# A change to a kernel

A Trainium2 kernel in Tile for eight cores. Each change is traced through the code before it is run; then its result is given, and at the end why.

## The inputs

From the reference program:

~~~python
kernel_name = 'mk_sandwich_d1_jaxref_r8_a65bbf'
~~~

The reference program's inputs, by name, type and shape, before any split over the cores:

~~~text
L0_attn_x: bfloat16 [4, 512, 256]
L0_attn_Wq: bfloat16 [256, 256]
L0_attn_Wk: bfloat16 [256, 256]
L0_attn_Wv: bfloat16 [256, 256]
L0_attn_Wo: bfloat16 [256, 256]
L0_ffn_gate_w: bfloat16 [16, 256]
L0_ffn_expert_gate_up: bfloat16 [16, 352, 256]
L0_ffn_expert_down: bfloat16 [16, 256, 176]
L0_ffn_shared_gate_up: bfloat16 [1408, 256]
L0_ffn_shared_down: bfloat16 [256, 704]
L0_ffn_shared_gate_vec: bfloat16 [1, 256]
~~~

## The kernel

This version passes the check below. Parts that the changes do not touch are left out, as marked.

~~~python
import numpy as np
from concourse import mybir
import concourse.bass as bass
F16 = mybir.dt.float16
BF = mybir.dt.bfloat16
F32 = mybir.dt.float32
I32 = mybir.dt.int32
ACT = mybir.ActivationFunctionType
ALU = mybir.AluOpType
EPS = 1e-5
G8 = [list(range(8))]
NT = 28
def input_shard_spec():
    return {
        "L0_attn_x": (("core_a", "core_b"), None, None),
        "L0_ffn_expert_gate_up": (("core_a", "core_b", "hbm"), None, None),
        "L0_ffn_expert_down": (("core_a", "core_b", "hbm"), None, None),
    }
def _constants():
    ident = np.eye(128, dtype=np.float32)
    perm = np.zeros((128, 256), np.float32)
    for hd in range(8):
        for d in range(16):
            perm[16 * hd + d, 32 * hd + d] = 1.0
            if d % 2 == 0:
                perm[16 * hd + d + 1, 32 * hd + 16 + d] = -1.0
            else:
                perm[16 * hd + d - 1, 32 * hd + 16 + d] = 1.0
    r = np.arange(128)
# ... lines 30 to 41 left out
    for p in range(128):
        d = p % 32
        tab[p] = cos[:, d // 2] if d < 16 else sin[:, (d - 16) // 2]
    by_half = []
    for h in range(2):
# ... lines 47 to 50 left out
class _Plan:
    LAT = 0.17
    FREES = 30.0
    DUR_FREE = {"big": 3, "one": 1, "two": 1}
    def __init__(self):
        self.ops = []
    def add(self, eng, dur, fn, deps=(), alloc=None, free=None, at=0.0, bias=0.0):
        op = {"e": eng, "d": dur, "fn": fn, "deps": [d for d in deps if d is not None], "alloc": alloc, "free": free, "at": at, "b": bias, "i": len(self.ops)}
        self.ops.append(op)
        return op
    def order(self):
        ops = self.ops
        users = [[] for _ in ops]
        for o in ops:
            for d in o["deps"]:
                users[d["i"]].append(o)
        for o in reversed(ops):
            o["rank"] = o["d"] + o["b"] + max([u["rank"] + self.LAT for u in users[o["i"]]], default=0.0)
        busy = {}
        freed = {k: [0.0] * n for k, n in self.DUR_FREE.items()}
        taken = {k: 0 for k in self.DUR_FREE}
        left = list(ops)
        done = []
        while left:
            best = {}
            for o in left:
                if any("t1" not in d for d in o["deps"]):
                    continue
                t = max([o["at"], busy.get(o["e"], 0.0)] + [d["t1"] + (self.LAT if d["e"] != "P" or o["e"] != "P" else 0.0) for d in o["deps"]])
                k = o["alloc"]
                if k:
                    if taken[k] >= len(freed[k]):
                        continue
                    t = max(t, freed[k][taken[k]] + self.LAT)
                best.setdefault(o["e"], []).append((t, o))
            assert best, "no step can start"
            pick = None
            for e, c in best.items():
                t0 = min(t for t, _ in c)
                t, o = max(((t, o) for t, o in c if t <= t0 + 0.05), key=lambda x: (x[1]["rank"] + (self.FREES if x[1]["free"] else 0.0), -x[1]["i"]))
                if pick is None or t < pick[0]:
                    pick = (t, o)
            t, o = pick
            o["t0"], o["t1"] = t, t + o["d"]
            busy[o["e"]] = o["t1"]
            if o["alloc"]:
                taken[o["alloc"]] += 1
            if o["free"]:
                freed[o["free"]].append(o["t1"])
            left.remove(o)
            done.append(o)
        done.sort(key=lambda o: o["t0"])
        return done
def kernel(tc, ins, outs):
    nc = tc.nc
    ET = mybir.EngineType
    with tc.manual_schedule(engines={ET.PE, ET.Activation, ET.DVE}):
        _body(tc, nc, ins, outs)
SUM_LO, SUM_HI = 1e-25, 1e30
NEG = -3.0e38
def _body(tc, nc, ins, outs):
    ET = mybir.EngineType
    c1_np, c2_np, tab_np, hq_np = _constants()
    c1_d = nc.inline_tensor(c1_np, name="c1")
# ... lines 115 to 119 left out
    with tc.sbuf_pool(name="sb", bufs=1) as sb, tc.sbuf_pool(name="wk", bufs=3) as wk, \
            tc.psum_pool(name="ps", bufs=1) as ps:
        def big(name):
            return ps.tile([128, 2, 512], F32, name=name, tag="big", bufs=3)
        def one(name, tag="one"):
            return ps.tile([128, 512], F32, name=name, tag=tag, bufs=1)
        nc.scalar.preload_act_table_set("natural_log_exp_and_others")
        xt = [sb.tile([128, 2, 256], BF, name="xt%d" % t) for t in range(2)]
        c1 = sb.tile([128, 384], F16, name="c1")
        c2 = sb.tile([128, 216], F16, name="c2")
        tab = sb.tile([128, 512], F16, name="tab")
        wn = {nm: sb.tile([128, 2, 256], BF, name="w" + nm) for nm in ("k", "q", "v", "o")}
        def load_x(t):
            nc.sync.dma_start(out=xt[t][:], in_=x_d[0, 256 * t:256 * t + 256, :].rearrange("(j p) d -> p j d", p=128))
        def load_w(nm, eng):
            eng.dma_start(out=wn[nm][:], in_=ins["L0_attn_W" + nm].rearrange("(b p) i -> p b i", p=128))
# ... lines 136 to 142 left out
        warm = sb.tile([128, 512], BF, name="warm")
        nc.vector.memset(warm[:], 0.0)
        pid = nc.sync.partition_id()
        h = nc.sync.snap(pid % 2)
        hq = sb.tile([128, 320], F16, name="hq")
        nc.sync.dma_start(out=hq[:], in_=hq_d[bass.ds(h, 1)].rearrange("o p c -> (o p) c"))
        dve_h = nc.vector.snap(nc.vector.partition_id() % 2)
        cnt = sb.tile([128, 2], F32, name="cnt")
        onec = sb.tile([128, 1], F32, name="onec")
        flag = sb.tile([1, 1], I32, name="flag")
        an = [sb.tile([128, 16, 32], F16, name="an%d" % t) for t in range(2)]
        aT = [sb.tile([128, 4, 128], F16, name="aT%d" % t) for t in range(2)]
        wop = sb.tile([128, 2, 16, 32], BF, name="wop")
# ... lines 156 to 159 left out
        VA = [sb.tile([128, 2, 16, 32], F16, name="VA%d" % t) for t in range(2)]
        eps = sb.tile([128, 1], F32, name="eps")
        nc.gpsimd.memset(eps[:], EPS)
        nc.gpsimd.dma_start(out=c2[:], in_=c2_d[:, :])
        for t in range(2):
            nc.vector.memset(VA[t][:, :, :, 16:32], 0.0)
            nc.vector.memset(VA[t][:, :, :, 16:17], 1.0)
        gnat = sb.tile([88, 8, 256], BF, name="gnat")
        snat = sb.tile([88, 2, 256], BF, name="snat")
        dnat = sb.tile([128, 2, 2, 176], BF, name="dnat")
        sdnat = sb.tile([128, 2, 96], BF, name="sdnat")
        xq = sb.tile([128, 2, 256], BF, name="xq")
        gw = sb.tile([17, 256], BF, name="gw")
# ... lines 173 to 182 left out
        GS = sb.tile([128, 16, 4, 6], BF, name="GS")
        GA = [sb.tile([128, 16, 4, 11], BF, name="GA%d" % i) for i in range(2)]
        D = [sb.tile([128, 256], BF, name="D%d" % i) for i in range(4)]
        nc.gpsimd.memset(GS[:, 8:16, :, 5], 0.0)
        dre = sb.tile([128, 2, 22, 2, 8], BF, name="dre")
        perm = c1[:, 0:256]
        ident = c1[:, 256:384]
        fold = c2[:, 0:128]
        p88 = c2[0:88, 128:216]
        mask = hq[:, 256:320]
        T = {}
        pl = _Plan()
        add = pl.add
        GB = 25.0
        NSTIR = 0
        U = 1.0 / 2.0
        def pe(cols):
            return cols * U / 1000.0
        def wtile(shape, dt, name, bufs=3):
            return wk.tile(shape, dt, name=name, tag=name, bufs=bufs)
        kept = {}
        def ptile(shape, dt, name):
            if name not in kept:
                kept[name] = sb.tile(shape, dt, name=name)
            return kept[name]
        def rsqrt(var, key, dep):
            def s0():
                T[key, "v"] = ptile([128, 1], F32, "v_" + key)
                nc.vector.tensor_scalar(out=T[key, "v"][:], in0=var(), scalar1=EPS, scalar2=256.0, op0=ALU.add, op1=ALU.mult)
            def s1():
                T[key, 0] = ptile([128, 1], F32, "y0_" + key)
                nc.vector.tensor_scalar(out=T[key, 0][:].bitcast(I32), in0=T[key, "v"][:].bitcast(I32), scalar1=-0.5, scalar2=1597463007.0, op0=ALU.mult, op1=ALU.add)
            def sa(k):
                def f():
                    T[key, "a"] = ptile([128, 1], F32, "a%d_%s" % (k, key))
                    nc.vector.scalar_tensor_tensor(out=T[key, "a"][:], in0=T[key, k][:], scalar=T[key, "v"][:, 0:1], in1=T[key, k][:], op0=ALU.mult, op1=ALU.mult)
                return f
            def sy(k, c):
                def f():
                    T[key, k + 1] = ptile([128, 1], F32, "y%d_%s" % (k + 1, key))
                    nc.vector.scalar_tensor_tensor(out=T[key, k + 1][:], in0=T[key, "a"][:], scalar=c, in1=T[key, k][:], op0=ALU.subtract, op1=ALU.mult)
                return f
            o = add("V", 0.07, s0, [dep])
            o = add("V", 0.07, s1, [o])
            for k, c in ((0, 3.0), (1, 12.0)):
                o = add("V", 0.13, sa(k), [o])
                o = add("V", 0.07, sy(k, c), [o])
            return o
        def ln(src, key, deps):
            def s0():
                T[key, "bs"] = ptile([128, 6], F32, "bs_" + key)
                nc.vector.bn_stats(out=T[key, "bs"][:], in_=src())
            def s1():
                T[key, "mv"] = ptile([128, 2], F32, "mv_" + key)
                nc.vector.bn_aggr(out=T[key, "mv"][:], in_=T[key, "bs"][:])
            o = add("V", 0.335, s0, deps)
            o = add("V", 0.075, s1, [o])
            return rsqrt(lambda: T[key, "mv"][:, 1:2], key, o)
        xn = [sb.tile([128, 2, 256], F16, name="xn%d" % t) for t in range(2)]
        xnT = [sb.tile([128, 2, 256], F16, name="xnT%d" % t) for t in range(2)]
        wT = {nm: [sb.tile([128, 512], BF, name="wT%s%d" % (nm, i)) for i in range(2)] for nm in ("k", "q")}
        wvT = sb.tile([128, 2, 256], BF, name="wvT")
        KT = [[sb.tile([128, 2, 256], F16, name="KT%d%d" % (t, g)) for g in range(2)] for t in range(2)]
        QT = [sb.tile([128, 4, 128], F16, name="QT%d" % t) for t in range(2)]
        mv1 = [sb.tile([128, 2, 2], F32, name="mv1_%d" % t) for t in range(2)]
        QA = [sb.tile([128, 4, 128], F16, name="QA%d" % t) for t in range(2)]
        o_xnT = []
        for t in range(2):
            def stat(j, t=t):
                def f():
                    T["bsx", t, j] = wtile([128, 6], F32, "bs_x", 4)
                    nc.vector.bn_stats(out=T["bsx", t, j][:], in_=xt[t][:, j, :])
                return f
            def aggr(j, t=t):
                return lambda: nc.vector.bn_aggr(out=mv1[t][:, j, :], in_=T["bsx", t, j][:])
            def rs(t=t):
                lv = wtile([128, 2], F32, "lv", 2)
                nc.scalar.activation(out=lv[:], in_=mv1[t][:, :, 1], func=ACT.Ln, bias=eps[:, 0:1])
                T["rs", t] = wtile([128, 2], F32, "rsx", 2)
                nc.scalar.activation(out=T["rs", t][:], in_=lv[:], func=ACT.Exp, scale=-0.5)
            def app(j, t=t):
                return lambda: nc.vector.tensor_scalar(out=xn[t][:, j, :], in0=xt[t][:, j, :], scalar1=mv1[t][:, j, 0:1], scalar2=T["rs", t][:, j:j + 1],
                                                       op0=ALU.subtract, op1=ALU.mult)
            def xtr(t=t):
                T["xp", t] = big("xp")[:, 0, :].bitcast(F16)[:, 0:512].rearrange("p (a b) -> p a b", a=2)
                for jj in range(2):
                    for hh in range(2):
                        nc.tensor.transpose(T["xp", t][:, hh, 128 * jj:128 * jj + 128], xn[t][:, jj, 128 * hh:128 * hh + 128], ident)
            at = (2.4, 3.25)[t]
            st = [add("V", 0.335, stat(j), at=at) for j in range(2)]
            ag = [add("V", 0.075, aggr(j), [st[j]], bias=3.0) for j in range(2)]
            r = add("A", 0.45, rs, ag)
            ap = [add("V", 0.256, app(j), [r]) for j in range(2)]
            xp = add("P", pe(512), xtr, ap, alloc="big")
            o_xnT.append(add("V", 0.331, lambda t=t: nc.vector.tensor_copy(xnT[t][:], T["xp", t]), [xp], free="big"))
        o_wT = {}
        for nm in ("q", "k"):
            def mm(nm=nm):
                T["wp", nm] = big("wp")
                for ih in range(2):
                    for b in range(2):
                        nc.tensor.matmul(T["wp", nm][:, ih, 256 * b:256 * b + 256], lhsT=wn[nm][:, b, 128 * ih:128 * ih + 128], rhs=perm, start=True, stop=True)
            def cp(ih, nm=nm):
                return lambda: nc.scalar.copy(wT[nm][ih][:], T["wp", nm][:, ih, :])
            o = add("P", pe(1024), mm, at=(3.6 if nm == "q" else 4.0), alloc="big")
            c0 = add("A", 0.478, cp(0), [o])
            c1_ = add("A", 0.478, cp(1), [o, c0], free="big")
            o_wT[nm] = [c0, c1_]
        def wvm():
            T["wvp"] = one("wvp", "two")
            wvv = T["wvp"][:].bitcast(F16)
            for b in range(2):
                for ih in range(2):
                    nc.tensor.transpose(wvv[:, 256 * ih + 128 * b:256 * ih + 128 * b + 128], wn["v"][:, b, 128 * ih:128 * ih + 128].bitcast(F16), ident)
        o = add("P", pe(512), wvm, at=6.7, alloc="two", bias=30.0)
        o_wv = add("A", 0.478, lambda: nc.scalar.copy(wvT[:], T["wvp"][:].bitcast(BF)[:, 0:512].rearrange("p (a b) -> p a b", a=2)), [o], free="two")
        o_QT, o_KT, o_VA = [], [[], []], []
        def proj(nm, t):
            def half(hf_):
                def f():
                    if hf_ == 0:
                        T["pr", nm, t] = big(nm + "p")
                    for g in (2 * hf_, 2 * hf_ + 1):
                        for ih in range(2):
                            nc.tensor.matmul(T["pr", nm, t][:, g // 2, 256 * (g % 2):256 * (g % 2) + 256], lhsT=wT[nm][ih][:, 128 * g:128 * g + 128],
                                             rhs=xnT[t][:, ih, :], start=(ih == 0), stop=(ih == 1))
                return f
            a = add("P", pe(1024), half(0), o_wT[nm] + [o_xnT[t]], alloc="big")
            return add("P", pe(1024), half(1), [a])
        for t in range(2):
            def qmul(t=t):
                src = T["pr", "q", t][:].rearrange("p b (a c g) -> p g (b a) c", a=2, g=2)[:, bass.ds(dve_h, 1)].rearrange("p o a c -> p (o a) c")
                nc.vector.tensor_tensor(out=QA[t][:], in0=src, in1=hq[:, 128 * t:128 * t + 128].unsqueeze(1).to_broadcast([128, 4, 128]), op=ALU.mult)
            def qfold(t=t):
                T["qs", t] = one("qs")
                nc.tensor.matmul(T["qs", t][:], lhsT=fold, rhs=QA[t][:].rearrange("p a b -> p (a b)"), start=True, stop=True)
            def kmul(g, t=t):
                return lambda: nc.vector.tensor_tensor(out=KT[t][g][:], in0=T["pr", "k", t][:, g, :].rearrange("p (a c) -> p a c", a=2),
                                                       in1=tab[:, 256 * t:256 * t + 256].unsqueeze(1).to_broadcast([128, 2, 256]), op=ALU.mult)
            def vmm(t=t):
                T["vp", t] = one("vp")
                for j in range(2):
                    for ih in range(2):
                        nc.tensor.matmul(T["vp", t][:, 256 * j:256 * j + 256], lhsT=xnT[t][:, ih, 128 * j:128 * j + 128], rhs=wvT[:, ih, :], start=(ih == 0), stop=(ih == 1))
# ... lines 327 to 335 left out
        def shp():
            T["sp"] = one("sp_", "two")
            sv = T["sp"][:].bitcast(F16).rearrange("p (a b) -> p a b", a=2)
            for hh in range(2):
                for gu in range(2):
                    nc.tensor.transpose(sv[:, 0, 256 * hh + 88 * gu:256 * hh + 88 * gu + 88], snat[:, gu, 128 * hh:128 * hh + 128].bitcast(F16), ident[0:88, 0:88])
                nc.tensor.transpose(sv[0:96, 1, 128 * hh:128 * hh + 128], sdnat[:, hh, :].bitcast(F16), ident)
        def shc(hh):
            def f():
                ssrc = T["sp"][:].bitcast(BF).rearrange("p (a b) -> p a b", a=2)[:, 0, 256 * hh:256 * hh + 176].rearrange("p (g q) -> p g q", g=2)
                nc.vector.tensor_copy(GS[:, :, 2 * hh:2 * hh + 2, 0:5], ssrc[:, :, 0:80].rearrange("p g (m q) -> p q g m", m=5))
                nc.vector.tensor_copy(GS[:, 0:8, 2 * hh:2 * hh + 2, 5], ssrc[:, :, 80:88].rearrange("p g q -> p q g"))
            return f
        def shd():
            nc.vector.tensor_copy(D[3][0:96, :], T["sp"][:].bitcast(BF).rearrange("p (a b) -> p a b", a=2)[0:96, 1, 0:256])
# ... lines 351 to 354 left out
        def gph(hh):
            def f():
                T["gp", hh] = one("gp", "two")
                gv = T["gp", hh][:].bitcast(F16)
                for j in range(8):
                    nc.tensor.transpose(gv[:, 88 * j:88 * j + 88], gnat[:, j, 128 * hh:128 * hh + 128].bitcast(F16), p88)
            return f
        def gcp(grp, hh):
            def f():
                src = T["gp", hh][:].bitcast(BF)[:, 0:704].rearrange("p (j r e c) -> p r e j c", j=8, r=2, e=2)
                dst = GA[grp][:, :, 2 * hh:2 * hh + 2, :].rearrange("p (e j) g t -> p e j (g t)", e=2)
                nc.vector.tensor_copy(dst, src[:, grp])
            return f
# ... lines 368 to 373 left out
        def dcopy():
            for hh in range(2):
                nc.gpsimd.tensor_copy(dre[:, hh], dnat[:, hh].rearrange("p e (t j) -> p t e j", j=8))
        def dtr():
            T["dp"] = one("dp", "two")[:]
            dv = T["dp"].bitcast(F16)
            for gr in range(3):
                n = (128, 128, 96)[gr]
                for hh in range(2):
                    src = dre[:, hh].rearrange("p t e j -> p (t e j)")[:, 128 * gr:128 * gr + n].bitcast(F16)
                    nc.tensor.transpose(dv[0:n, 256 * gr + 128 * hh:256 * gr + 128 * hh + 128], src, ident)
            for hh in range(2):
                nc.tensor.transpose(dv[:, 768 + 32 * hh:768 + 32 * hh + 17], gw[:, 128 * hh:128 * hh + 128].bitcast(F16), ident[0:17, 0:17])
        def dcp(gr):
            n = (128, 128, 96)[gr]
            return lambda: nc.vector.tensor_copy(D[gr][0:n, :], T["dp"].bitcast(BF)[0:n, 256 * gr:256 * gr + 256])
        gwT = sb.tile([128, 2, 17], BF, name="gwT")
        o = add("G", 0.85, dcopy, at=6.4)
        o = add("P", pe(768), dtr, [o], alloc="two", bias=GB)
        def gwc():
            nc.vector.tensor_copy(gwT[:], T["dp"].bitcast(BF)[:, 768:832].rearrange("p (a b) -> p a b", a=2)[:, :, 0:17])
# ... lines 395 to 399 left out
        GSall = sb.tile([128, 8 * 16, 4, 6], BF, name="GSall")
        GAall = [sb.tile([128, 8 * 16, 4, 11], BF, name="GAall%d" % i) for i in range(2)]
        DS = sb.tile([128, 6, 256], BF, name="DS")
        DA = sb.tile([128, 8, 256], BF, name="DA")
        DB = sb.tile([128, 8, 256], BF, name="DB")
        DC = sb.tile([128, 6, 256], BF, name="DC")
        def send_weights():
            gpat = "R p c -> S p R c"
            dpat = "R (t p) f -> S (R p) t f"
            def gop(dst, src):
                return (dst[:].rearrange("p (r q) a t -> p r (q a t)", r=8), src[:].rearrange("p q a t -> p (q a t)"), gpat, dst)
            sends = [gop(GSall, GS), (DS[:], D[3][0:96, :], dpat, DS), gop(GAall[0], GA[0]), (DA[:], D[0][:], dpat, DA),
                     gop(GAall[1], GA[1]), (DB[:], D[1][:], dpat, DB), (DC[:], D[2][0:96, :], dpat, DC)]
            with tc.collective(replica_groups=G8, shared_outs=[s_[3][:] for s_ in sends], sems=7) as cc:
                incs = [cc.remote_dma_broadcast_einops(d, s_, remote_sem=cc.sems[i], repeat=pat, sizes={"p": 16} if pat is dpat else None) for i, (d, s_, pat, _) in enumerate(sends)]
                for i, s_ in enumerate(sends):
                    cc.wait_inc(cc.sems[i], incs[i], acquire=[s_[3][:]])
        nop = lambda: None
        x_GS = add("X", 2.1, nop, [o_GS])
# ... lines 419 to 425 left out
        def w_gu(t, k, hh):
            if t >= 22:
                return GSall[:, :, 2 * hh + k, t - 22]
            return GAall[t // 11][:, :, 2 * hh + k, t % 11]
        def w_d(t):
            if t >= 22:
                return DS[:, t - 22, :]
            return (DA, DB, DC)[t // 8][:, t % 8, :]
        def x_up(t):
            return x_GS if t >= 22 else (x_G0, x_G1)[t // 11]
        def x_down(t):
            return x_DS if t >= 22 else (x_DA, x_DB, x_DC)[t // 8]
        WoT = sb.tile([128, 4, 256], BF, name="WoT")
        def wpad():
            nc.gpsimd.tensor_copy(wop[:, :, :, 0:16], wn["o"][:].rearrange("p b (h d) -> p b h d", d=16))
        def wom():
            T["op"] = one("op_", "two")
            ov = T["op"][:].bitcast(F16)
            for b in range(2):
                for g in range(4):
                    nc.tensor.transpose(ov[:, 256 * g + 128 * b:256 * g + 128 * b + 128], wop[:, b, 4 * g:4 * g + 4, :].rearrange("p h d -> p (h d)").bitcast(F16), ident)
        def woc():
            nc.vector.tensor_copy(WoT[:].rearrange("p a b -> p (a b)"), T["op"][:].bitcast(BF))
        o = add("G", 0.85, wpad, at=7.3)
        o = add("P", 0.5, wom, [o], alloc="two", bias=10.0)
        o_wo = add("V", 0.66, woc, [o], free="two")
        NB = {0: (128, 64), 1: (128, 128, 128, 64)}
        W = {0: 192, 1: 448}
        def att_pair(t, i):
            g, pr = i // 2, i % 2
            def f():
                sx = T["sx", t, i] = big("sx")
                for kb in range(len(NB[t])):
                    n = NB[t][kb]
                    for j in range(2):
                        rows = slice(64 * pr + 32 * j, 64 * pr + 32 * j + 32)
                        nc.tensor.matmul(sx[:, j, 128 * kb:128 * kb + n], lhsT=KT[kb // 2][g // 2][rows, g % 2, 128 * (kb % 2):128 * (kb % 2) + 128], rhs=QT[t][rows, g, 128 - n:128],
                                         start=True, stop=True, tile_position=(64 * pr + 32 * j, 0))
            return f
        def att_exp(t, i):
            def f():
                px = T["px", t, i] = wtile([128, 2, W[t]], BF, "px%d" % t, 8)
                nc.scalar.activation(out=px[:], in_=T["sx", t, i][:, :, 0:W[t]], func=ACT.Exp)
            return f
        def att_mask(t, i):
            def f():
                px = T["px", t, i]
                vx = px[:, :, W[t] - 192:W[t]].rearrange("p i (a c) -> p i a c", c=64)[:, :, 0:3:2, :]
                nc.vector.tensor_tensor(out=vx, in0=vx, in1=mask.unsqueeze(1).unsqueeze(1).to_broadcast([128, 2, 2, 64]), op=ALU.mult)
            return f
        def att_pv(t, g):
            def f():
                if g == 0:
                    T["po", t] = one("po%d" % t)
                po = T["po", t]
                nb = len(NB[t])
                for kb in range(nb):
                    n = NB[t][kb]
                    for j in range(4):
                        hd = 4 * g + j
                        nc.tensor.matmul(po[32 * j:32 * j + 32, 128 * g + 128 - n:128 * g + 128], lhsT=VA[kb // 2][:, kb % 2, hd, :], rhs=T["px", t, hd // 2][:, j % 2, 128 * kb:128 * kb + n],
                                         start=(kb == 0), stop=(kb == nb - 1), skip_group_check=True, tile_position=(0, 32 * j))
            return f
        x1 = [sb.tile([128, 256], F32, name="x1_%d" % t) for t in range(2)]
        x1c = [sb.tile([128, 256], F32, name="x1c_%d" % t) for t in range(2)]
        xn2T = [sb.tile([128, 2, 128], F16, name="xn2T%d" % t) for t in range(2)]
        cwsg = [sb.tile([128, 2, 128], BF, name="cwsg%d" % t) for t in range(2)]
        o_x2, o_cw, o_x1c, o_po, o_exp, o_ok, o_res = [], [], [], [], [], [], {}
        def attention(t, prev):
            pvs = None
            for g in range(4):
                ms = []
                for i in (2 * g, 2 * g + 1):
                    deps = [o_QT[t], o_KT[0][g // 2]] + ([o_KT[1][g // 2]] if t else []) + [prev]
                    prev = add("P", (0.15, 0.35)[t], att_pair(t, i), deps, alloc="big", bias=(4.0, 0.0)[t])
                    e = add("A", (0.371, 0.798)[t], att_exp(t, i), [prev], free="big")
                    o_exp.append(e)
                    ms.append(add("V", 0.2, att_mask(t, i), [e]))
                pvs = add("P", (0.25, 0.5)[t], att_pv(t, g), ms + [o_VA[0]] + ([o_VA[1]] if t else []) + ([pvs] if pvs else []), alloc=(None if pvs else "one"))
            o_po.append(pvs)
            return prev
        def mid(t):
            key = "m%d" % t
            def n_1():
                T[key, "pT"] = wtile([128, 16, 32], F32, "pT", 2)
                nc.vector.transpose(out=T[key, "pT"][:].rearrange("p a b -> p (a b)"), in_=T["po", t][:])
            def n0():
                T[key, "rc"] = wtile([128, 16], F32, "rc", 2)
                nc.vector.reciprocal(out=T[key, "rc"][:], in_=T[key, "pT"][:, :, 16])
            def n1():
                nc.vector.tensor_tensor(out=an[t][:, :, 0:16], in0=T[key, "pT"][:, :, 0:16], in1=T[key, "rc"][:].unsqueeze(2).to_broadcast([128, 16, 16]), op=ALU.mult)
            def n4():
                nc.vector.transpose(out=aT[t][:].rearrange("p a b -> p (a b)"), in_=an[t][:].rearrange("p a b -> p (a b)"))
            def n2():
                T[key, "cl"] = wtile([128, 16], F32, "cl", 2)
                nc.vector.tensor_scalar(out=T[key, "cl"][:], in0=T[key, "pT"][:, :, 16], scalar1=SUM_LO, scalar2=SUM_HI, op0=ALU.max, op1=ALU.min)
            def n3():
                T[key, "eq"] = wtile([128, 16], F32, "eq", 2)
                nc.vector.scalar_tensor_tensor(out=T[key, "eq"][:], in0=T[key, "cl"][:], scalar=1.0, in1=T[key, "pT"][:, :, 16], op0=ALU.mult, op1=ALU.is_equal, accum_out=cnt[:, t:t + 1])
            o = ot = add("V", 0.66, n_1, [o_po[t]], free="one")
            o = add("V", 0.17, n0, [o])
            o = add("V", 0.335, n1, [o])
            o = add("V", 0.6, n4, [o])
            n = add("V", 0.1, n2, [ot])
            o_ok.append(add("V", 0.1, n3, [n]))
            return o
        def wo_ln(t, o):
            key = "m%d" % t
            first = len(pl.ops)
            def tr(src, name):
                def f():
                    T[key, name] = one("tp", "two")[:].bitcast(F16)
                    for kk in range(2):
                        nc.tensor.transpose(T[key, name][:, 128 * kk:128 * kk + 128], T[key, src][:, 128 * kk:128 * kk + 128], ident)
                return f
            def wo():
                T[key, "wo"] = one("wo", "two")
                for kk in range(4):
                    nc.tensor.matmul(T[key, "wo"][:, 0:256], lhsT=aT[t][:, kk, :], rhs=WoT[:, kk, :], start=(kk == 0), stop=(kk == 3))
            o = add("P", 0.85, wo, o + [o_wo], alloc="two", bias=(0.0, 12.0)[t])
            o = ln(lambda: T[key, "wo"][:, 0:256], "a" + key, [o])
            def res():
                nc.vector.scalar_tensor_tensor(out=x1[t][:], in0=T[key, "wo"][:, 0:256], scalar=T["a" + key, 2][:, 0:1], in1=xq[:, t, :], op0=ALU.mult, op1=ALU.add)
            o_res[t] = o = add("V", 0.396, res, [o], free="two")
            o = ln(lambda: x1[t][:], "b" + key, [o])
            def nrm():
                T[key, "xn2"] = ptile([128, 256], F16, "xn2_" + key)
                nc.vector.tensor_scalar(out=T[key, "xn2"][:], in0=x1[t][:], scalar1=T["b" + key, "mv"][:, 0:1], scalar2=T["b" + key, 2][:, 0:1], op0=ALU.subtract, op1=ALU.mult)
            o = add("V", 0.32, nrm, [o])
            o = add("P", pe(256), tr("xn2", "tp2"), [o], alloc="two")
            o = add("V", 0.2, lambda: nc.vector.tensor_copy(xn2T[t][:], T[key, "tp2"][:, 0:256].rearrange("p (a b) -> p a b", a=2)), [o], free="two")
            o_x2.append(o)
            def c0():
                T[key, "mr"] = ptile([128, 1], F32, "mr_" + key)
                nc.vector.tensor_tensor(out=T[key, "mr"][:], in0=T["a" + key, "mv"][:, 0:1], in1=T["a" + key, 2][:], op=ALU.mult)
            def c1f():
                nc.vector.tensor_scalar(out=x1c[t][:], in0=x1[t][:], scalar1=T[key, "mr"][:, 0:1], scalar2=None, op0=ALU.subtract)
            o = add("V", 0.07, c0, [o_res[t]])
            o_x1c.append(add("V", 0.263, c1f, [o]))
            return pl.ops[first:]
        def router(t, o):
            key = "m%d" % t
            def r0():
                T[key, "lg"] = one("lg", "two")
                for kk in range(2):
                    nc.tensor.matmul(T[key, "lg"][:, 0:17], lhsT=xn2T[t][:, kk, :], rhs=gwT[:, kk, :], start=(kk == 0), stop=(kk == 1))
            def r1():
                T[key, "l"] = wtile([128, 17], F32, "l", 2)
                nc.vector.tensor_copy(T[key, "l"][:], T[key, "lg"][:, 0:17])
            def r2():
                T[key, "m8"] = wtile([128, 8], F32, "m8", 2)
                nc.vector.max(out=T[key, "m8"][:], in_=T[key, "l"][:, 0:16])
            def r3():
                ls = T[key, "ls"] = wtile([128, 17], F32, "ls", 2)
                nc.vector.tensor_scalar(out=ls[:, 16:17], in0=T[key, "l"][:, 16:17], scalar1=-1.0, scalar2=None, op0=ALU.mult)
                nc.vector.tensor_scalar(out=ls[:, 0:16], in0=T[key, "l"][:, 0:16], scalar1=T[key, "m8"][:, 0:1], scalar2=None, op0=ALU.subtract)
            def r4():
                T[key, "e"] = wtile([128, 17], F32, "e", 2)
                nc.scalar.activation(out=T[key, "e"][:], in_=T[key, "ls"][:], func=ACT.Tanh, scale=0.5)
            def r5():
                m4 = T[key, "m4"] = wtile([128, 8], F32, "m4", 2)
                nc.vector.tensor_copy(m4[:, 0:4], T[key, "m8"][:, 0:4])
                nc.vector.memset(m4[:, 4:8], 3.0e38)
            def r6():
                T[key, "rl"] = wtile([128, 16], F32, "rl", 2)
                nc.vector.match_replace(out=T[key, "rl"][:], in_to_replace=T[key, "m4"][:], in_values=T[key, "l"][:, 0:16], imm_value=-3.0e38)
            def r7():
                T[key, "sel"] = wtile([128, 16], F32, "sel", 2)
                nc.vector.tensor_tensor(out=T[key, "sel"][:], in0=T[key, "rl"][:], in1=T[key, "l"][:, 0:16], op=ALU.not_equal)
            def r8():
                dn = T[key, "dn"] = wtile([128, 16], F32, "dn", 2)
                sg = T[key, "sg"] = wtile([128, 1], F32, "sg", 2)
                nc.vector.tensor_scalar(out=dn[:], in0=T[key, "e"][:, 0:16], scalar1=-1.0, scalar2=1.0, op0=ALU.mult, op1=ALU.add)
                nc.vector.tensor_scalar(out=sg[:], in0=T[key, "e"][:, 16:17], scalar1=-0.5, scalar2=0.5, op0=ALU.mult, op1=ALU.add)
            def r9():
                T[key, "rd"] = wtile([128, 16], F32, "rd", 2)
                nc.vector.reciprocal(out=T[key, "rd"][:], in_=T[key, "dn"][:])
            def r10():
                T[key, "ex"] = wtile([128, 16], F32, "ex", 2)
                nc.vector.scalar_tensor_tensor(out=T[key, "ex"][:], in0=T[key, "e"][:, 0:16], scalar=1.0, in1=T[key, "rd"][:], op0=ALU.add, op1=ALU.mult)
            def r11():
                T[key, "sgx"] = wtile([128, 128], F16, "sgx", 2)
                nc.vector.tensor_copy(T[key, "sgx"][:], T[key, "sg"][:].to_broadcast([128, 128]))
            def r12():
                T[key, "w"] = wtile([128, 16], F32, "w", 2)
                T[key, "sm"] = wtile([128, 1], F32, "sm", 2)
                nc.vector.scalar_tensor_tensor(out=T[key, "w"][:], in0=T[key, "sel"][:], scalar=1.0, in1=T[key, "ex"][:], op0=ALU.mult, op1=ALU.mult, accum_out=T[key, "sm"][:])
            def r13():
                T[key, "rr"] = wtile([128, 1], F32, "rr", 2)
                nc.vector.reciprocal(out=T[key, "rr"][:], in_=T[key, "sm"][:])
            def r14():
                T[key, "cwx"] = wtile([128, 128], F16, "cwx", 2)
                nc.vector.tensor_scalar(out=T[key, "cwx"][:].rearrange("p (e j) -> p e j", j=8), in0=T[key, "w"][:].unsqueeze(2).to_broadcast([128, 16, 8]),
                                        scalar1=T[key, "rr"][:, 0:1], scalar2=None, op0=ALU.mult)
            def r15():
                T[key, "cp"] = one("cp", "two")[:].bitcast(F16)
                nc.tensor.transpose(T[key, "cp"][:, 128:256], T[key, "sgx"][:], ident)
                nc.tensor.transpose(T[key, "cp"][:, 0:128], T[key, "cwx"][:], ident)
            o = add("P", 0.1, r0, o + [o_gw], alloc="two")
            o1 = add("V", 0.08, r1, [o], free="two")
            o2 = add("V", 0.085, r2, [o1])
            o = add("V", 0.2, r3, [o2])
            o4 = add("A", 0.108, r4, [o, o_exp[-1]])
            o5 = add("V", 0.14, r5, [o2])
            o5 = add("V", 0.085, r6, [o5])
            o5 = add("V", 0.085, r7, [o5])
            o8 = add("V", 0.145, r8, [o4])
            o = add("V", 0.17, r9, [o8])
            o = add("V", 0.085, r10, [o])
            o11 = add("V", 0.135, r11, [o8])
            o = add("V", 0.085, r12, [o, o5])
            o = add("V", 0.075, r13, [o])
            o = add("V", 0.196, r14, [o])
            o = add("P", 0.13, r15, [o, o11], alloc="two")
            o_cw.append(add("V", 0.2, lambda: nc.vector.tensor_copy(cwsg[t][:], T[key, "cp"][:, 0:256].rearrange("p (a b) -> p a b", a=2)), [o], free="two"))
        prev = attention(0, None)
        attention(1, prev)
        o_silu = add("A", 1.283, lambda: nc.scalar.preload_act_table_set("silu_and_others"), [o_exp[-1]], bias=30.0)
        n_0 = mid(0)
        n_1 = mid(1)
        steps = wo_ln(0, [n_0])
        def stir():
            w_ = big("stir")
            for b in range(2):
                nc.tensor.matmul(w_[:, b, :], lhsT=warm[:, 0:128], rhs=warm[:], start=True, stop=True)
        o = o_po[1]
        for _ in range(NSTIR):
            o = add("P", 0.5, stir, [o], alloc="big", free="big")
        def ck0():
            T["ck"] = one("ck", "two")
            for t in range(2):
                nc.tensor.matmul(T["ck"][0:1, 0:1], lhsT=cnt[:, t:t + 1], rhs=onec[:], start=(t == 0), stop=(t == 1))
        def ck1():
            nc.vector.tensor_scalar(out=flag[:], in0=T["ck"][0:1, 0:1], scalar1=-4096.0, scalar2=None, op0=ALU.add)
        o = add("P", 0.1, ck0, o_ok, alloc="two")
        o = add("V", 0.07, ck1, [o], free="two")
        def careful():
            nc.scalar.preload_act_table_set("natural_log_exp_and_others")
            M = sb.tile([128, 256], F32, name="M")
            mt = one("mt", "two")[:].bitcast(F16)
            nc.vector.memset(M[0:64, 128:256], NEG)
            nc.vector.memset(M[64:128, 0:128], 0.0)
            nc.tensor.transpose(mt[0:64, 0:128], mask, ident)
            nc.tensor.transpose(mt[64:128, 128:256], mask, ident, tile_position=(0, 64))
            for b in range(2):
                r, c = slice(64 * b, 64 * b + 64), slice(128 * b, 128 * b + 128)
                nc.vector.tensor_scalar(out=M[r, c], in0=mt[r, c], scalar1=-NEG, scalar2=NEG, op0=ALU.mult, op1=ALU.add)
            su = sb.tile([128, 2, 16], F32, name="su")
            mx = sb.tile([128, 2, 16], F32, name="mx")
            for t in range(2):
                nk = 256 * t + 256
                P = sb.tile([128, 16, nk], F16, name="P%d" % t, tag="P")
                for hd in range(16):
                    g, rows = hd // 4, slice(32 * (hd % 4), 32 * (hd % 4) + 32)
                    sc = one("sc")
                    for k in range(t + 1):
                        nc.tensor.matmul(sc[:, 256 * k:256 * k + 256], lhsT=QT[t][rows, g, :], rhs=KT[k][g // 2][rows, g % 2, :], start=True, stop=True, tile_position=(rows.start, 0))
                    sm = wtile([128, 512], F32, "c_s", 1)
                    if t:
                        nc.vector.tensor_copy(sm[:, 0:256], sc[:, 0:256])
                    nc.vector.tensor_tensor(out=sm[:, nk - 256:nk], in0=sc[:, nk - 256:nk], in1=M[:], op=ALU.add)
                    nc.vector.tensor_reduce(out=mx[:, t, hd:hd + 1], in_=sm[:, 0:nk], axis=mybir.AxisListType.X, op=ALU.max, negate=True)
                    nc.scalar.activation(out=P[:, hd, :], in_=sm[:, 0:nk], func=ACT.Exp, bias=mx[:, t, hd:hd + 1], accum_out=su[:, t, hd:hd + 1])
                nc.vector.reciprocal(out=su[:, t], in_=su[:, t])
                with tc.For_i(0, 16, iteration_sync="reg_based") as hd:
                    p1 = wtile([128, 512], F16, "c_p", 1)
                    nc.vector.tensor_copy(p1[:, 0:nk], P[:, bass.ds(hd, 1), :].rearrange("p o k -> p (o k)"))
                    v1 = wtile([128, 4, 16], F16, "c_v", 2)
                    for k in range(t + 1):
                        nc.vector.tensor_copy(v1[:, 2 * k:2 * k + 2, :], VA[k][:, :, bass.ds(hd, 1), 0:16].rearrange("p b o d -> p b (o d)"))
                    pt = one("pt", "two")[:].bitcast(F16)
                    for b in range(nk // 128):
                        nc.tensor.transpose(pt[:, 128 * b:128 * b + 128], p1[:, 128 * b:128 * b + 128], ident)
                    pT = wtile([128, 512], F16, "c_t", 1)
                    nc.vector.tensor_copy(pT[:, 0:nk], pt[:, 0:nk])
                    ov = one("ov", "two")
                    for b in range(nk // 128):
                        nc.tensor.matmul(ov[:, 0:16], lhsT=pT[:, 128 * b:128 * b + 128], rhs=v1[:, b, :], start=(b == 0), stop=(b == nk // 128 - 1))
                    s1 = wtile([128, 1], F32, "c_s1", 2)
                    nc.vector.tensor_copy(s1[:], su[:, t, bass.ds(hd, 1)])
                    dst = an[t][:, bass.ds(hd, 1), 0:16].rearrange("p o d -> p (o d)")
                    nc.vector.tensor_scalar(out=dst, in0=ov[:, 0:16], scalar1=s1[:, 0:1], scalar2=None, op0=ALU.mult)
            for t in range(2):
                at = one("c_at", "two")[:].bitcast(F16)
                for g in range(4):
                    nc.tensor.transpose(at[:, 128 * g:128 * g + 128], an[t][:, 4 * g:4 * g + 4, :].rearrange("p h d -> p (h d)"), ident)
                nc.vector.tensor_copy(aT[t][:].rearrange("p a b -> p (a b)"), at[:, 0:512])
            for s_ in steps:
                if s_.get("out"):
                    s_["fn"]()
            nc.scalar.preload_act_table_set("silu_and_others")
        def branch():
            v = nc.values_load(flag[0:1, 0:1], engines=mybir.ALL_ENGINES, skip_runtime_bounds_check_because="only compared with zero")
            with tc.If(v != 0, preferred_fallthrough_block=False):
                was = dict(T)
                careful()
                T.clear()
                T.update(was)
        o_if = add("B", 0.4, branch, [o, n_1, o_silu, o_res[0]])
        router(0, [o_if, o_x2[0]])
        steps1 = wo_ln(1, [n_1, o_if])
        router(1, [o_x2[1]])
        quads = [(22, 23, 24, 25), (26, 27, 0, 1)] + [tuple(range(2 + 4 * i, 6 + 4 * i)) for i in range(5)]
        def up(k):
            t, q = k // 7, quads[k % 7]
            def f():
                gu = T["gu", k] = big("gu")
                for b in range(2):
                    for ti, tile in enumerate(q):
                        for hh in range(2):
                            nc.tensor.matmul(gu[:, b, 128 * ti:128 * ti + 128], lhsT=w_gu(tile, b, hh), rhs=xn2T[t][:, hh, :], start=(hh == 0), stop=(hh == 1))
            return f
        def silu(k):
            def f():
                T["hs", k] = wtile([128, 512], BF, "hs", 12)
                nc.scalar.activation(out=T["hs", k][:], in_=T["gu", k][:, 0, :], func=ACT.Silu)
            return f
        def mul(k):
            def f():
                T["ht", k] = wtile([128, 4, 128], BF, "ht", 12)
                nc.vector.tensor_tensor(out=T["ht", k][:].rearrange("p a b -> p (a b)"), in0=T["gu", k][:, 1, :], in1=T["hs", k][:], op=ALU.mult)
            return f
        def scale(k, eng):
            t, qi = k // 7, k % 7
            def f():
                h2 = T["h2", k] = wtile([128, 4, 128], BF, "h2", 12)
                for (a, b, which) in (((0, 4, 1),), ((0, 2, 1), (2, 4, 0)))[qi] if qi < 2 else ((0, 4, 0),):
                    eng.tensor_tensor(out=h2[:, a:b, :], in0=T["ht", k][:, a:b, :], in1=cwsg[t][:, which, :].unsqueeze(1).to_broadcast([128, b - a, 128]), op=ALU.mult)
            return f
        def down(k):
            t, qi = k // 7, k % 7
            def f():
                if qi == 0:
                    T["y", t] = one("y%d" % t, ("one", "two")[t])
                for ti, tile in enumerate(quads[qi]):
                    nc.tensor.matmul(T["y", t][:, 0:256], lhsT=T["h2", k][:, ti, :], rhs=w_d(tile), start=(qi == 0 and ti == 0), stop=(qi == 6 and ti == 3))
            return f
        o_y = []
        pu = pd = None
        for k in range(14):
            t, q = k // 7, quads[k % 7]
            pu = add("P", pe(2048), up(k), [pu, o_send, o_if, o_x2[t]] + [x_up(i) for i in q], alloc="big")
            s_ = add("A", 0.478, silu(k), [pu, o_exp[-1]])
            m_ = add("V", 0.602, mul(k), [s_], free="big")
            if k >= 5 and k % 2 == 0:
                c_ = add("G", 1.15, scale(k, nc.gpsimd), [m_, o_cw[t], x_DC])
            else:
                c_ = add("V", 0.37, scale(k, nc.vector), [m_, o_cw[t]])
            pd = add("P", pe(1024), down(k), [pd, c_, o_send] + [x_down(i) for i in q], alloc=(("one", "two")[t] if k % 7 == 0 else None))
            if k % 7 == 6:
                o_y.append(pd)
        every = [sb.tile([128, 8, 256], BF, name="every%d" % t) for t in range(2)]
        def fin_norm(t, rs):
            def f():
                T["t0", t] = wtile([128, 256], F32, "t0", 2)
                nc.vector.tensor_scalar(out=T["t0", t][:], in0=T["y", t][:, 0:256], scalar1=T["f%d" % t, "mv"][:, 0:1], scalar2=rs()[:, 0:1], op0=ALU.subtract, op1=ALU.mult)
            return f
        def fin_out(t):
            def f():
                ob = wtile([128, 256], BF, "ob", 2)
                nc.vector.tensor_tensor(out=ob[:], in0=T["t0", t][:], in1=x1c[t][:], op=ALU.add)
                with tc.collective(replica_groups=G8, shared_outs=[every[t][:]], sems=1) as cc:
                    inc = cc.remote_dma_broadcast_einops(every[t][:], ob[:], remote_sem=cc.sems[0], repeat="R p f -> S p R f")
                    cc.wait_inc(cc.sems[0], inc, acquire=[every[t][:]])
                nc.sync.dma_start(out=out_d[:, :, :].rearrange("b (t p h) d -> t p b (h d)", t=2, h=2)[t],
                                  in_=every[t][:].rearrange("p (b h) d -> p b (h d)", h=2))
            return f
        o = ln(lambda: T["y", 0][:, 0:256], "f0", [o_y[0]])
        o = add("V", 0.33, fin_norm(0, lambda: T["f0", 2]), [o], free="one")
        add("V", 0.26, fin_out(0), [o, o_x1c[0]])
        o_ld = add("A", 1.283, lambda: nc.scalar.preload_act_table_set("natural_log_exp_and_others"), [s_])
        def fs0():
            T["f1", "bs"] = wtile([128, 6], F32, "bs_f1")
            nc.vector.bn_stats(out=T["f1", "bs"][:], in_=T["y", 1][:, 0:256])
        def fs1():
            T["f1", "mv"] = wtile([128, 2], F32, "mv_f1")
            nc.vector.bn_aggr(out=T["f1", "mv"][:], in_=T["f1", "bs"][:])
        def frs():
            lv = wtile([128, 1], F32, "lvf")
            nc.scalar.activation(out=lv[:], in_=T["f1", "mv"][:, 1:2], func=ACT.Ln, bias=eps[:, 0:1])
            T["f1", "rs"] = wtile([128, 1], F32, "rsf")
            nc.scalar.activation(out=T["f1", "rs"][:], in_=lv[:], func=ACT.Exp, scale=-0.5)
        o = add("V", 0.335, fs0, [o_y[1]])
        o = add("V", 0.075, fs1, [o])
        o = add("A", 0.45, frs, [o, o_ld])
        o = add("V", 0.33, fin_norm(1, lambda: T["f1", "rs"]), [o], free="two")
        add("V", 0.26, fin_out(1), [o, o_x1c[1]])
        wps = big("wps")
        for i in range(7):
            nc.tensor.matmul(wps[:, 0, :], lhsT=warm[:, 0:128], rhs=warm[:], start=True, stop=True)
        for o in pl.order():
            o["fn"]()
            o["out"] = True
~~~

## The check

Each version is built for the chip and then run in the instruction-level simulator with its race detector on. The run must end, and the outputs must be finite and agree with the reference within bounds. A version can fail by a data race, a semaphore race, a deadlock, NaN or inf, wrong values, a read of memory that it has not written, or a refusal by the build. The simulator fills memory that was never written with NaN and refuses most reads of bytes that still belong to an earlier tile. Tile gives a tile its slot at its first write; tiles of one tag take their slots in the order in which the code first writes them, while other ready work may be reordered; a deadlock over slots is found when the kernel is built.

## Change 1, to the kernel above

~~~diff
--- before.py
+++ after.py
@@ -194,7 +194,7 @@
         pl = _Plan()
         add = pl.add
         GB = 25.0
-        NSTIR = 0
+        NSTIR = 10
         U = 1.0 / 2.0
         def pe(cols):
             return cols * U / 1000.0
@@ -228,7 +228,14 @@
                 o = add("V", 0.13, sa(k), [o])
                 o = add("V", 0.07, sy(k, c), [o])
             return o
-        def ln(src, key, deps):
+        def rsqrt_act(var, key, dep):
+            def s0():
+                lv = ptile([128, 1], F32, "lv_" + key)
+                nc.scalar.activation(out=lv[:], in_=var(), func=ACT.Ln, bias=eps[:, 0:1])
+                T[key, 2] = ptile([128, 1], F32, "rs_" + key)
+                nc.scalar.activation(out=T[key, 2][:], in_=lv[:], func=ACT.Exp, scale=-0.5)
+            return add("A", 0.42, s0, [dep])
+        def ln(src, key, deps, act=False):
             def s0():
                 T[key, "bs"] = ptile([128, 6], F32, "bs_" + key)
                 nc.vector.bn_stats(out=T[key, "bs"][:], in_=src())
@@ -237,7 +244,7 @@
                 nc.vector.bn_aggr(out=T[key, "mv"][:], in_=T[key, "bs"][:])
             o = add("V", 0.335, s0, deps)
             o = add("V", 0.075, s1, [o])
-            return rsqrt(lambda: T[key, "mv"][:, 1:2], key, o)
+            return (rsqrt_act if act else rsqrt)(lambda: T[key, "mv"][:, 1:2], key, o)
         xn = [sb.tile([128, 2, 256], F16, name="xn%d" % t) for t in range(2)]
         xnT = [sb.tile([128, 2, 256], F16, name="xnT%d" % t) for t in range(2)]
         wT = {nm: [sb.tile([128, 512], BF, name="wT%s%d" % (nm, i)) for i in range(2)] for nm in ("k", "q")}
@@ -490,7 +497,7 @@
         x1c = [sb.tile([128, 256], F32, name="x1c_%d" % t) for t in range(2)]
         xn2T = [sb.tile([128, 2, 128], F16, name="xn2T%d" % t) for t in range(2)]
         cwsg = [sb.tile([128, 2, 128], BF, name="cwsg%d" % t) for t in range(2)]
-        o_x2, o_cw, o_x1c, o_po, o_exp, o_ok, o_res = [], [], [], [], [], [], {}
+        o_x2, o_cw, o_x1c, o_po, o_exp, o_ok, o_res, o_rs2 = [], [], [], [], [], [], {}, {}
         def attention(t, prev):
             pvs = None
             for g in range(4):
@@ -539,15 +546,16 @@
                         nc.tensor.transpose(T[key, name][:, 128 * kk:128 * kk + 128], T[key, src][:, 128 * kk:128 * kk + 128], ident)
                 return f
             def wo():
-                T[key, "wo"] = one("wo", "two")
+                T[key, "wo"] = one("wo", ("two", "one")[t])
                 for kk in range(4):
                     nc.tensor.matmul(T[key, "wo"][:, 0:256], lhsT=aT[t][:, kk, :], rhs=WoT[:, kk, :], start=(kk == 0), stop=(kk == 3))
-            o = add("P", 0.85, wo, o + [o_wo], alloc="two", bias=(0.0, 12.0)[t])
-            o = ln(lambda: T[key, "wo"][:, 0:256], "a" + key, [o])
+            o = add("P", 0.85, wo, o + [o_wo], alloc=("two", "one")[t], bias=(0.0, 12.0)[t])
+            o = ln(lambda: T[key, "wo"][:, 0:256], "a" + key, [o], t == 0)
             def res():
                 nc.vector.scalar_tensor_tensor(out=x1[t][:], in0=T[key, "wo"][:, 0:256], scalar=T["a" + key, 2][:, 0:1], in1=xq[:, t, :], op0=ALU.mult, op1=ALU.add)
-            o_res[t] = o = add("V", 0.396, res, [o], free="two")
-            o = ln(lambda: x1[t][:], "b" + key, [o])
+            o_res[t] = o = add("V", 0.396, res, [o], free=("two", "one")[t])
+            o = ln(lambda: x1[t][:], "b" + key, [o], t == 0)
+            o_rs2[t] = o
             def nrm():
                 T[key, "xn2"] = ptile([128, 256], F16, "xn2_" + key)
                 nc.vector.tensor_scalar(out=T[key, "xn2"][:], in0=x1[t][:], scalar1=T["b" + key, "mv"][:, 0:1], scalar2=T["b" + key, 2][:, 0:1], op0=ALU.subtract, op1=ALU.mult)
@@ -625,7 +633,7 @@
             o1 = add("V", 0.08, r1, [o], free="two")
             o2 = add("V", 0.085, r2, [o1])
             o = add("V", 0.2, r3, [o2])
-            o4 = add("A", 0.108, r4, [o, o_exp[-1]])
+            o4 = add("A", 0.108, r4, [o, o_silu])
             o5 = add("V", 0.14, r5, [o2])
             o5 = add("V", 0.085, r6, [o5])
             o5 = add("V", 0.085, r7, [o5])
@@ -640,17 +648,16 @@
             o_cw.append(add("V", 0.2, lambda: nc.vector.tensor_copy(cwsg[t][:], T[key, "cp"][:, 0:256].rearrange("p (a b) -> p a b", a=2)), [o], free="two"))
         prev = attention(0, None)
         attention(1, prev)
-        o_silu = add("A", 1.283, lambda: nc.scalar.preload_act_table_set("silu_and_others"), [o_exp[-1]], bias=30.0)
         n_0 = mid(0)
         n_1 = mid(1)
         steps = wo_ln(0, [n_0])
+        o_silu = add("A", 1.283, lambda: nc.scalar.preload_act_table_set("silu_and_others"), [o_exp[-1], o_rs2[0]], bias=30.0)
         def stir():
             w_ = big("stir")
-            for b in range(2):
-                nc.tensor.matmul(w_[:, b, :], lhsT=warm[:, 0:128], rhs=warm[:], start=True, stop=True)
+            nc.tensor.matmul(w_[:, 0, :], lhsT=warm[:, 0:128], rhs=warm[:], start=True, stop=True)
         o = o_po[1]
         for _ in range(NSTIR):
-            o = add("P", 0.5, stir, [o], alloc="big", free="big")
+            o = add("P", 0.3, stir, [o], alloc="big", free="big")
         def ck0():
             T["ck"] = one("ck", "two")
             for t in range(2):
@@ -713,7 +720,8 @@
             for s_ in steps:
                 if s_.get("out"):
                     s_["fn"]()
-            nc.scalar.preload_act_table_set("silu_and_others")
+            if o_silu.get("out"):
+                nc.scalar.preload_act_table_set("silu_and_others")
         def branch():
             v = nc.values_load(flag[0:1, 0:1], engines=mybir.ALL_ENGINES, skip_runtime_bounds_check_because="only compared with zero")
             with tc.If(v != 0, preferred_fallthrough_block=False):
@@ -721,7 +729,7 @@
                 careful()
                 T.clear()
                 T.update(was)
-        o_if = add("B", 0.4, branch, [o, n_1, o_silu, o_res[0]])
+        o_if = add("B", 0.4, branch, [o, n_1, o_res[0]])
         router(0, [o_if, o_x2[0]])
         steps1 = wo_ln(1, [n_1, o_if])
         router(1, [o_x2[1]])
@@ -765,7 +773,7 @@
         for k in range(14):
             t, q = k // 7, quads[k % 7]
             pu = add("P", pe(2048), up(k), [pu, o_send, o_if, o_x2[t]] + [x_up(i) for i in q], alloc="big")
-            s_ = add("A", 0.478, silu(k), [pu, o_exp[-1]])
+            s_ = add("A", 0.478, silu(k), [pu, o_silu])
             m_ = add("V", 0.602, mul(k), [s_], free="big")
             if k >= 5 and k % 2 == 0:
                 c_ = add("G", 1.15, scale(k, nc.gpsimd), [m_, o_cw[t], x_DC])
~~~

### Trace

1. The diff in order.
- `NSTIR` goes 0 to 10: ten `stir` steps, PSUM tag "big".
- New `rsqrt_act`: ScalarE Ln and Exp, tiles `lv_<key>`, `rs_<key>`, both [128,1] F32; it sets `T[key, 2]`.
- `ln` gains `act`, selecting it.
- `o_rs2` is a new dict.
- `wo_ln`: for t=1 `wo` moves to tag "one" (alloc, tile and free); t=0 stays in "two" and uses `act`.
- `r4` and `silu(k)` wait on `o_silu` in place of `o_exp[-1]`.
- `o_silu` moves below `wo_ln(0)` and also waits on `o_rs2[0]`.
- `stir` writes one half, [128,512], duration 0.3.
- `careful` reloads the silu set only if `o_silu` is out.
- `o_if` drops `o_silu`.

2. Does `rsqrt_act` give the value that `rsqrt` gave? Old: v = 256(var+EPS), y0 ≈ 1/sqrt(v). First trip c=3: a≈1, y1=(1-3)y0=-2/sqrt(v). Second c=12: a=4, y2=(4-12)(-2)/sqrt(v)=16/sqrt(v)=1/sqrt(var+EPS). New: `ACT.Ln, bias=eps` then `Exp, scale=-0.5` gives exp(-0.5 ln(var+EPS)). Same sign and scale. Readers take `T["a" + key, 2]` and `T["b" + key, 2]`, which is what `T[key, 2] = ptile(...)` sets for keys "am0" and "bm0". `eps` is filled by `nc.gpsimd.memset(eps[:], EPS)` and already serves as this bias in `rs`. The variance is SBUF fp32; a [128,1] bias is legal on ScalarE. Values hold.

3. Which activation table is live at each function? Order for t=0: `natural_log_exp_and_others` from the start; "am0" precedes `res`, then "bm0" = `o_rs2[0]`; `o_silu` waits for it and the last exp. The Trainium skill's ScalarE page says that the set holds both exp and ln, and that a function outside the active set gives a wrong result without a fault. Tanh and Silu now name `o_silu`, which replaces the order once carried by `o_if`. `o_rs2[0]` is filled in `wo_ln(0)`, one line before its read. Closed for the untaken path.

4. And inside the branch? `careful` loads the log set, then replays those `steps` that are out, Ln and Exp included, and only afterwards reloads silu. Case `o_silu` out: both sides leave with silu. Case not out: both leave with the log set, and a "bm0" step planned later still finds it. The replay uses the same kept tiles, since `ptile` is keyed by name, and `T` is restored. Both cases agree.

5. Does `stir` fit its slots? Three "big" slots of two banks plus "one" and "two" make 8 banks; the tag is unchanged. One stir writes [128,512] fp32, exactly one bank, `start=True, stop=True`, from `warm`, memset at the top. Trip 1 depends on `o_po[1]`, so every earlier exp that frees a "big" tile is emitted. Trips 4, 7 and 10 reuse slots of tiles whose only accessor is a TensorE matmul, so no other engine's release is awaited. The last stir leaves nothing for a reader; `o` is overwritten by the `ck0` step.

6. Can stirs mix with `up(k)` and stall? With po1 done at time T, ten stirs take about 3.0. `o_if` needs `n_1`: 0.17+0.66+0.17+0.335+0.6 and delays, about T+2.45, then 0.17+0.4+0.17, so `up(0)` starts near T+3.2 or later. At most a stir or so overlaps, and `mul(0)` does not need a later stir. Three slots absorb that.

7. Does tag "one" stay acyclic with `wo` of t=1? po1 is freed by `n_1`; `wo` for t=1 depends on `[n_1, o_if]`; `res` frees it; y0 takes the tag at `down(0)` and `fin_norm(0)` frees it. If the planner put y0 first, downs 0 to 6 need only t=0 data, so y0 would still finish and `wo` would follow. `careful` uses "one" for `sc`: po1 is gone by then and both later users wait on `o_if`. No holder crosses the branch.

8. Does a "two" tile cross the branch? `careful` allocates `mt`, `pt`, `ov` and `c_at` in the single slot "two". `wo` of t=0 is freed by `res`, a dependency of `o_if`; `ck` is freed by `ck1`, also one. `r0` comes after `o_if`. That leaves `tp2` of t=0: if its transposes were emitted before the branch and its copy after, `careful` would wait for a slot whose release lies behind it.

9. When does that `tp2` fall? Call E the end of the last t=0 exp. po0 ≈ E+0.8, `n_0` ≈ E+3, `wo` ≈ E+4.2, "am0" about E+6, `res` E+6.6, "bm0" about E+7.6, `nrm` about E+8.1. po1 is near E+8.0, so `tp2` becomes ready about when the stirs start, not safely earlier.

10. What does the planner choose there? A stir scores its rank plus FREES: the first about 4.5+30=34.5, the last 30.3. `tp2` ranks about 22 (fourteen ups of 1.19 plus a tail near 5.5). `ck0` ranks about 33.8, through `o_if` and `wo` of t=1 with bias 12. So stirs beat a late `tp2` until about E+11, while `ck0` slips in near E+9.5 and the branch falls near E+10.6. Then `tp2` is emitted wholly after the branch and takes "two" there. If it got in before the first stir, its copy carries the 30 bonus and finishes near E+8.7 or behind a VectorE step, still before the branch, which waits 0.17 beyond `n4`. The harmful window is a `tp2` start in about the last 0.3 before the branch, a span the stirs occupy. Likely clear, though the left-out weight steps shift these numbers and the margin is an estimate.

11. Partial replays: with `nrm` out and `tp2` not out, the replay includes `nrm` and rewrites `xn2_m0`; the later `tp2` reads that. Correct on both sides.

12. Weighing. Tables, values, banks and tag "one" close. The riskiest new access is the pair of Ln and Exp steps on ScalarE; `[o_exp[-1], o_rs2[0]]` and `if o_silu.get("out")` close it. The residual doubt is a deadlock over "two" if the t=0 `tp2` straddles the branch. The forecast is a pass.

Verdict before the run: it passes the check (chance of passing: 77 in 100).

### Result

The version deadlocked.

~~~text
concourse.bass_interp.DeadlockException: Deadlock detected!
Tile mt_758 (needed by I-755, BassTileConditionalBlock from kernel.py::727) is waiting for a slot of tag 'two' of pool 'ps' (bufs=1); all of that tag's slots are held by tp_745.
If the tiles on a line above must be live at the same time, raise bufs= for their tag or give some of them another tag.
Core 0, ins I-1087, InstTensorCopy from kernel.py::564 deadlocked waiting for instruction I-755, BassTileConditionalBlock from kernel.py::727 to start in instruction I-1087
Core 0, ins I-1089, InstMatmult from kernel.py::551 deadlocked waiting for instruction I-1065, InstTensorCopy from kernel.py::719 to complete in instruction I-1089
Core 0, ins I-1089, InstMatmult from kernel.py::551 deadlocked waiting for instruction I-755, BassTileConditionalBlock from kernel.py::727 to start in instruction I-1089
Core 0, ins I-1089, InstMatmult from kernel.py::551 deadlocked waiting for instruction I-1014, InstMatmult from kernel.py::689 to start in instruction I-1089
Core 0, ins I-1090, InstMatmult from kernel.py::551 deadlocked waiting for instruction I-1065, InstTensorCopy from kernel.py::719 to complete in instruction I-1090
Core 0, ins I-1090, InstMatmult from kernel.py::551 deadlocked waiting for instruction I-1014, InstMatmult from kernel.py::689 to start in instruction I-1090
Core 0, ins I-1090, InstMatmult from kernel.py::551 deadlocked waiting for instruction I-1089, InstMatmult from kernel.py::551 to start in instruction I-1090
Core 0, ins I-1091, InstMatmult from kernel.py::551 deadlocked waiting for instruct
~~~

## Why change 1 failed

Another version passed the same check. Against the failing version:

~~~diff
--- before.py
+++ after.py
@@ -76,6 +76,8 @@
             for o in left:
                 if any("t1" not in d for d in o["deps"]):
                     continue
+                if o["e"] == "B" and any(len(freed[k]) - n != taken[k] for k, n in self.DUR_FREE.items()):
+                    continue
                 t = max([o["at"], busy.get(o["e"], 0.0)] + [d["t1"] + (self.LAT if d["e"] != "P" or o["e"] != "P" else 0.0) for d in o["deps"]])
                 k = o["alloc"]
                 if k:
@@ -99,7 +101,6 @@
                 freed[o["free"]].append(o["t1"])
             left.remove(o)
             done.append(o)
-        done.sort(key=lambda o: o["t0"])
         return done
 def kernel(tc, ins, outs):
     nc = tc.nc
~~~

The message says that `mt_758`, which `careful` creates inside the conditional block, needs the one slot of tag 'two', and that `tp_745` holds it. `tp_745` is a tile of `tr`, `one("tp", "two")`. `wo_ln` plans one `tr` step, `tr("xn2", "tp2")`; t=1's depends on `o_if`, so this one is t=0's. The copy that frees it is I-1087: counted from the diff's line numbers, `kernel.py::564` is the copy into `xn2T[t]`. It waits for the conditional block to start. So the transposes were emitted before the branch and the copy after it: the block waits for the slot and the slot waits for the block.

Nothing in the plan forbids that. `o_if` depends on `[o, n_1, o_res[0]]`, none of which is the `tp2` copy. It is a step on engine "B" with `alloc=None`, so `order` never asks whether a slot is free, although `careful` takes PSUM tiles of 'two' and "one". Change 1 altered the timings (`rsqrt_act`, the stirs, `o_silu` off `o_if`) so that the branch fell in that gap.

The repair holds "B" back until `len(freed[k]) - n == taken[k]` for every tag, and drops `done.sort(key=lambda o: o["t0"])`, which could move the branch in front of steps picked before it. Together they cure it. The deciding rule, one slot held across a block that needs it, is in the code and the message.

On a chip. The build stops while the instructions are being ordered, so no program exists and nothing reaches a chip.

The trace in hindsight. Step 8 named the fault exactly; steps 9 and 10 then closed it by estimated times: "The harmful window is a `tp2` start in about the last 0.3 before the branch, a span the stirs occupy." That assumed planner times without running `order`, though lines left out shift them. `order` picks the earliest start first and lets rank decide only within 0.05 on one engine, so a stir's rank keeps `tp2` out only while that stir could start within 0.05 of it; before the first stir and after the last the stirs bar nothing. The safe question was whether any dependency or slot count ties the branch to the `tp2` copy; `add("B", 0.4, branch, [o, n_1, o_res[0]])` shows that none does.

Step 7's "No holder crosses the branch" is right for tag "one", but not for 'two'. Step 10's claim that `tp2` and its copy would fall on one side of the branch is contradicted by the message. Step 8's "That leaves `tp2` of t=0" was also too narrow: `sp_`, `gp` and `dp` take 'two' as well, and `o_if` names none of their copies. Step 6 considered "big" only for `up(k)`; `careful` takes no "big" tile, so that omission cost nothing.

The passing version holds the branch until no planned PSUM tag has a holder.

To carry over. When a planned step opens a block that takes PSUM slots itself, look for a dependency or slot count that empties each tag before it; estimated times do not close the gap, least of all when a change moves steps or loosens the block's dependencies.
